# A change to a kernel

A Trainium2 kernel in raw Bass. Each change is traced through the code before it is run; then its result is given, and at the end why.

## The kernel

This version passes the check below. Parts that the changes do not touch are left out, as marked.

~~~python
from contextlib import ExitStack
import numpy as np
import concourse.bass as bass
import concourse.mybir as mybir
F32 = mybir.dt.float32
F32R = mybir.dt.float32r
ALU = mybir.AluOpType
ACT = mybir.ActivationFunctionType
AX = mybir.AxisListType
C, H, W = 64, 56, 56
HW = H * W
G, CPG = 8, 8
EPS = 1e-5
NCH = 7
NX = 4
CH = HW // NCH
EARLY = 8
NT = 25
HALF_KEYS = 24
PAIR = 2 * NT - 1
QC = 392
PIECES = ((0, 3), (3, 6), (6, 8))
NP = len(PIECES)
GROUPS = [range(a, b) for a, b in ((0, 4), (4, 8), (8, 12), (12, 16), (16, 19), (19, 22), (22, 25))]
LAST_GROUPS = GROUPS[:-1] + [range(22, 24), range(24, 25)]
BATCHES = [range(0, 7), range(7, 13), range(13, 19), range(19, 25)]
RING = 10
HALF = 1536
POOL_OF = (2, 2, 2, 2, 2, 1, 0)
POOLED = [t for g, (r, m) in enumerate(zip(GROUPS, POOL_OF)) for t in (r[:m] if g else r[1:1 + m])]
POOLED_IN = 5
LAT = 60
SHARE = 21
CENTRE_FIRST = (3, 4, 5, 0, 1, 2, 6, 7, 8)
SUM = -1
def base(n):
    return PAIR * (n // 2) + (NT - 1) * (n % 2)
def keys_of(n, t):
    return t if n % 2 == 0 else t - 1 if t else HALF_KEYS
def tiles_of(s):
    p, r = divmod(s, PAIR)
    return ([(2 * p, r)] if r < NT else []) + ([(2 * p + 1, r - NT + 1)] if r >= NT - 1 else [])
def groups(n, n_img):
    return LAST_GROUPS if n == n_img - 1 else GROUPS
def group_of(n, t, n_img):
    return next(g for g, r in enumerate(groups(n, n_img)) if t in r)
class Fill:
    def __init__(self, kind, n, i, j, first, last, n_img):
        self.kind, self.n, self.i, self.j, self.first, self.last = kind, n, i, j, first, last
        tiles = BATCHES[i] if kind == "g" else groups(n, n_img)[i]
        width = {"g": 1, "o": 2, "z": 4}[kind]
        tiles = [t for t in tiles if kind != "z" or t not in POOLED]
        if kind == "z" and i == POOLED_IN:
            tiles.append(SUM)
        self.units = [[(t, h) for h in range(width)] for t in tiles]
# ... lines 56 to 70 left out
    fills, ended, cleared = [], {}, {}
# ... lines 72 to 76 left out
    cur, at, mode = None, 0, 0
    cols = {"S": 128, "g": 128, "o": 64, "z": 32}
    def units_at(f, after):
        t, h = f.units[after][0]
        return end_add.get((f.n, POOLED[-1], f.j), inf) + LAT if t == SUM else 0.0
# ... lines 82 to 216 left out
def layer0(nc, ctx, memory, a, x, yd, hld, n_img):
    def sb(name, shape, dt=F32):
        return memory.enter_context(nc.sbuf_tensor("l0_" + name, shape, dt))
    def sem(name):
        return ctx.enter_context(nc.semaphore("l0_" + name))
    X2 = [sb(f"X2{i}", [128, HW]) for i in range(NX)]
    XH = [sb(f"XH{i}", [128, CH], F32R) for i in range(2)]
    XX = [sb(f"XX{i}", [128, CH], F32R) for i in range(4)]
    P2 = [sb(f"P2{i}", [128, 2, CH]) for i in range(3)]
    XB = [sb(f"XB{i}", [128, 4, CH]) for i in range(3)]
    U = [sb(f"U{i}", [128, 4, CH]) for i in range(3)]
    self_ = sb("self", [128, 3, 128])
    sel = sb("sel", [128, 3, 128], F32R)
    R = sb("R", [128, 32])
# ... lines 231 to 235 left out
    WT = sb("WT", [128, 2, 128])
# ... lines 237 to 240 left out
    YO = [sb(f"YO{i}", [128, HW]) for i in range(2)]
    TH = sb("TH", [128, HW // 4])
    HO = [sb(f"HO{i}", [128, HW // 4], F32R) for i in range(2)]
    LO = [sb(f"LO{i}", [128, HW // 4], F32R) for i in range(2)]
    SEL = memory.enter_context(nc.psum_tensor("l0_SEL", [128, 2, 2, 512], F32))
    TY = [memory.enter_context(nc.psum_tensor(f"l0_TY{i}", [128, 512], F32)) for i in range(4)]
    s_c = sem("c")
    s_ld = [sem(f"ld{i}") for i in range(NX)]
    s_st = [sem(f"st{i}") for i in range(2)]
    s_th = sem("th")
    s_hl = [sem(f"hl{i}") for i in range(2)]
    v_w = sem("vw")
    v_wt = sem("vwt")
    p_w = sem("pw")
    p_sel = sem("psel")
    p_t = sem("pt")
    p_y = sem("py")
    a_s = sem("as")
    g_m = sem("gm")
    g_x = sem("gx")
    g_h = sem("gh")
    v_t = sem("vt")
    NU = NCH * n_img
    def t_use(u, j):
        return 4 * u + j + max(0, u - 1)
    def y_use(u):
        return 4 * min(u + 2, NU) + u
    def cols(u):
        return slice((u % NCH) * CH, (u % NCH + 1) * CH)
    def stored(e):
        for n in range(max(0, n_img - 2), n_img):
            e.wait_ge(s_st[n % 2], 64 * (n // 2 + 1))
            e.wait_ge(s_hl[n % 2], 128 * (n // 2 + 1))
    def read(e):
        e.wait_ge(a_s, 3 * NU)
        e.wait_ge(v_t, y_use(NU - 1) + 1)
    def sync(e, early):
        def load(n):
            if n >= NX:
                e.wait_ge(g_x, NCH * (n - NX + 1))
            for b in range(4):
                c = 32 * (b // 2)
                e.dma_start(X2[n % NX][32 * b:32 * b + 32, :], x[n, c:c + 32]).then_inc(s_ld[n % NX], 16)
        def split_out(n):
            e.wait_ge(g_h, 2 * n + 2)
            for part, t in enumerate((HO[n % 2], LO[n % 2])):
                for j in range(4):
                    w = slice(HW // 4 * j, HW // 4 * (j + 1))
                    e.dma_start(hld[n, part, :, w], t[32 * j:32 * j + 32, :].bitcast(F32)).then_inc(s_hl[n % 2], 16)
        load(0)
        for k in range(2):
            e.dma_start(be3[64 * k:64 * k + 64, :, :].rearrange("p m c -> p (m c)"),
                        a["be3"][k].partition_broadcast(64)).then_inc(s_c, 16)
        for dst, src in ((W3[:, :, :], a["W3"]), (W2[:, :, :], a["W2"]), (self_[:, :, :], a["sel"]), (Mm[:, :], a["Mm"])):
            e.dma_start(dst, src).then_inc(s_c, 16)
        for n in range(1, min(NX, n_img)):
            load(n)
        for n in range(n_img):
            e.wait_ge(v_t, y_use(NCH * n + NCH - 1) + 1)
            if n >= 1:
                e.wait_ge(g_h, 2 * n)
            for j in range(4):
                w = slice(HW // 4 * j, HW // 4 * (j + 1))
                for m in range(2):
                    e.dma_start(TH[32 * j + 16 * m:32 * j + 16 * m + 16, :], YO[n % 2][32 * m:32 * m + 16, w])\
                     .then_inc(s_th, 16)
            for m in range(4):
                e.dma_start(yd[n, 16 * m:16 * m + 16], YO[n % 2][32 * m:32 * m + 16, :]).then_inc(s_st[n % 2], 16)
            if n + NX < n_img:
                load(n + NX)
            if n >= 1:
                split_out(n - 1)
            if n == min(EARLY, n_img - 1):
                for i in range(min(2, n_img - 1)):
                    e.wait_ge(s_st[i], 64)
                    e.wait_ge(s_hl[i], 128)
                early()
        split_out(n_img - 1)
        stored(e)
    def gpsimd(e):
        def masked(u):
            n = u // NCH
            if u % NCH == 0:
                e.wait_ge(s_ld[n % NX], 64 * (n // NX + 1))
            if u >= 2:
                e.wait_ge(g_x, u - 1)
            e.tensor_scalar(XH[u % 2][:, :], X2[n % NX][:, cols(u)], vec[:, 1:2], 0.0, ALU.mult, ALU.add)\
             .then_inc(g_m, 1)
        def parts(u):
            e.wait_ge(g_m, u + 1)
            if u >= 4:
                e.wait_ge(p_sel, 3 * (u - 3))
            e.tensor_tensor(XX[u % 4][:, :], X2[(u // NCH) % NX][:, cols(u)], XH[u % 2][:, :].bitcast(F32),
                            ALU.subtract).then_inc(g_x, 1)
        def split(n):
            e.wait_ge(s_th, 128 * (n + 1))
            if n >= 2:
                e.wait_ge(s_hl[n % 2], 128 * (n // 2))
            e.tensor_copy(HO[n % 2][:, :], TH[:, :]).then_inc(g_h, 1)
            e.wait_ge(g_h, 2 * n + 1)
            e.tensor_tensor(LO[n % 2][:, :], TH[:, :], HO[n % 2][:, :].bitcast(F32), ALU.subtract).then_inc(g_h, 1)
        e.wait_ge(s_c, 16 * 12)
        masked(0)
        for u in range(NU):
            if u + 1 < NU:
                masked(u + 1)
            parts(u)
            n, r = divmod(u - 12, NCH)
            if r == 0 and n >= 0:
                split(n)
        for n in range(max(0, (NU - 1 - 12) // NCH + 1), n_img):
            split(n)
    def scalar(e, roots):
        for dst, src in ((W1[:, :, :], a["W1"]), (vec[:, :], a["vec"]), (R[:, :], a["R"]), (bias[:, :], a["bias"])):
            e.dma_start(dst, src).then_inc(s_c, 16)
        for k in range(2):
            e.dma_start(be2[64 * k:64 * k + 64, :, :].rearrange("p m c -> p (m c)"),
                        a["be2"][k].partition_broadcast(64)).then_inc(s_c, 16)
        roots()
        for u in range(NU):
            e.wait_ge(p_sel, 3 * u + 1)
            if u >= 3:
                e.wait_ge(p_t, 2 * (u - 2))
            e.activation(P2[u % 3][:, :, :], SEL[:, (3 * u) % 2, :, 0:CH], ACT.Square, bias=vec[:, 0:1])\
             .then_inc(a_s, 1)
            for k in range(2):
                e.wait_ge(p_sel, 3 * u + 2 + k)
                if u >= 3 and k == 0:
                    e.wait_ge(v_t, t_use(u - 3, 3) + 1)
                e.activation(XB[u % 3][:, k::2, :], SEL[:, (3 * u + 1 + k) % 2, :, 0:CH], ACT.Copy).then_inc(a_s, 1)
    def vector(e):
        k = [0]
        def link(ins):
            ins.then_inc(v_w, 1)
            k[0] += 1
            e.wait_ge(v_w, k[0])
# ... lines 377 to 391 left out
        def outer(u, j):
            e.wait_ge(p_t, 2 * u + j // 2 + 1)
            e.wait_ge(a_s, 3 * u + 2 + j % 2)
            if u >= 3:
                e.wait_ge(p_y, u - 2)
            e.tensor_tensor(U[u % 3][:, j, :], TY[t_use(u, j) % 4][:, 0:CH], XB[u % 3][:, j, :], ALU.mult)\
             .then_inc(v_t, 1)
        def close(u):
            n = u // NCH
            e.wait_ge(p_y, u + 1)
            if u % NCH == 0 and n >= 2:
                e.wait_ge(s_st[n % 2], 64 * (n // 2))
                e.wait_ge(s_th, 128 * (n - 1))
            e.tensor_scalar(YO[n % 2][:, cols(u)], TY[y_use(u) % 4][:, 0:CH], bt[:, 0:1], None, ALU.add)\
             .then_inc(v_t, 1)
        for u in range(NU):
            for j in range(4):
                outer(u, j)
            if u >= 1:
                close(u - 1)
        close(NU - 1)
    def tensor(e):
        def select(u, s):
            i = 3 * u + s
            if s == 0:
                e.wait_ge(g_x, u + 1)
            if i >= 2:
                e.wait_ge(a_s, i - 1)
            for h in range(2):
                r = slice(64 * h, 64 * h + 64)
                ins = e.matmul(SEL[:, i % 2, h, 0:CH], sel[r, s, :], XX[u % 4][r, :], start=True, stop=True)
            ins.then_inc(p_sel, 1)
        def products(u, h):
            if h == 0:
                e.wait_ge(a_s, 3 * u + 1)
            k = t_use(u, 2 * h + 1)
            if k >= 4:
                e.wait_ge(v_t, k - 3)
            for j in range(2):
                r = slice(64 * j, 64 * j + 64)
                ins = e.matmul(TY[t_use(u, 2 * h + j) % 4][:, 0:CH], WT[r, h, :], P2[u % 3][r, h, :],
                               start=True, stop=True)
            ins.then_inc(p_t, 1)
        def sums(u):
            e.wait_ge(v_t, max(t_use(u, 3) + 1, y_use(u) - 3))
            for m in range(4):
                ins = e.matmul(TY[y_use(u) % 4][32 * m:32 * m + 32, 0:CH], R[:, :], U[u % 3][:, m, :],
                               start=True, stop=True)
            ins.then_inc(p_y, 1)
        e.wait_ge(v_wt, 1)
        e.matmul(TY[0][:, 0:256], Mm[:, :], W3[:, :, :].rearrange("p m c -> p (m c)"), start=True, stop=True)\
         .then_inc(p_w, 1)
        for s in range(3):
            select(0, s)
        e.wait_ge(v_wt, 2)
        for u in range(NU):
            ahead = u + 1 < NU
            if ahead:
                select(u + 1, 0)
            products(u, 0)
            if ahead:
                select(u + 1, 1)
            products(u, 1)
            if ahead:
                select(u + 1, 2)
            if u >= 1:
                sums(u - 1)
        sums(NU - 1)
    return sync, gpsimd, scalar, vector, tensor, stored, read
def build(nc, a, out, n_img):
    x = a["x"].rearrange("n c h w -> n c (h w)")
    out = out.rearrange("n c h w -> n c (h w)")
    yd = nc.dram_tensor("yd", (n_img, C, HW), F32, kind="Internal").ap()
    hld = nc.dram_tensor("hld", (n_img, 2, 32, HW), F32, kind="Internal").ap()
    pe_order, dve_order, pool_order, fills, ended, _ = plan(n_img)
    total = PAIR * n_img // 2
    index = {(f.kind, f.n, f.i, f.j): k for k, f in enumerate(fills)}
    ctx = ExitStack()
    with ctx:
        def sb(name, shape, dt=F32):
            return ctx.enter_context(nc.sbuf_tensor("at_" + name, shape, dt))
        def sem(name):
            return ctx.enter_context(nc.semaphore("at_" + name))
        THM = [sb(f"THM{i}", [128, HW], F32R) for i in range(2)]
        THS = sb("THS", [128, 2 * HALF], F32R)
        THL = sb("THL", [128, 2, 128], F32R)
        YT = [sb(f"YT{i}", [65, 896]) for i in range(2)]
        GT = [sb(f"GT{i}", [128, NT, C]) for i in range(2)]
        ZC = sb("ZC", [98, 32])
        MX = sb("MX", [128, 4, NP])
        NM = sb("NM", [128, 4])
        ZS = sb("ZS", [128, 4])
        RZ = sb("RZ", [128, 4])
        ones = sb("ones", [128, 3, 32])
        WG = sb("WG", [65, C])
        bn1 = sb("bn1", [65, 5, C])
        bn2 = sb("bn2", [128, 5])
        bq = sb("bq", [128, 5])
        w9 = sb("w9", [128, 9])
# ... lines 491 to 495 left out
        ACC = sb("ACC", [128, 4, QC])
        ZACC = sb("ZACC", [128, 2, QC])
        OUTB = sb("OUTB", [128, HW // 2])
        CIN = sb("CIN", [128, 30, 58])
        ZB = sb("ZB", [128, 30, 56])
        ZP = sb("ZP", [128, HW])
        last = n_img - 1
        OUTL = GT[1 - last % 2][:, :, :].rearrange("p t c -> p (t c)")[:, 0:HW // 2]
        CINL = ZP[:, 0:30 * 58].rearrange("p (r w) -> p r w", w=58)
        spread = THL[:, :, :].bitcast(F32).rearrange("p i (k c) -> p (i k) c", c=64)
        PS = ctx.enter_context(nc.psum_tensor("at_S", [128, 2, 3, 512], F32))
        AV = [ctx.enter_context(nc.psum_tensor(f"at_AV{i}", [128, 512], F32)) for i in range(2)]
        att = nc.dram_tensor("att", (2, C, HW), F32, kind="Internal").ap()
        zd = nc.dram_tensor("zd", (2, HW), F32, kind="Internal").ap()
        rzd = nc.dram_tensor("rzd", (2, HW), F32, kind="Internal").ap()
        s_c = sem("c")
        s_thm = [sem(f"thm{i}") for i in range(2)]
        s_ths = [sem(f"ths{i}") for i in range(2)]
        s_thl = sem("thl")
        s_yt = [sem(f"yt{i}") for i in range(2)]
# ... lines 516 to 518 left out
        s_ep = sem("ep")
        s_out = sem("out")
        g_ms = sem("gms")
        g_w = sem("gw")
        g_done = sem("gdone")
        g_cl = sem("gcl")
        g_fin = sem("gfin")
        s_ol = sem("ol")
        s_halo = sem("halo")
        v_rl = sem("vrl")
        v_ol = sem("vol")
        v_sc = sem("vsc")
        v_bd = sem("vbd")
        pe_b = sem("peb")
        g_add = sem("gadd")
        a_sq = sem("asq")
        v_w = sem("vw")
        v_wt = sem("vwt")
        v_ms = sem("vms")
        v_nm = sem("vnm")
        v_fin = sem("vfin")
        v_m = sem("vm")
        v_r = sem("vr")
        v_ev = sem("vev")
        v_rc = sem("vrc")
        pe_s = sem("pes")
# ... lines 545 to 548 left out
        def added(n, t, h):
            return 2 * (len(POOLED) * n + POOLED.index(t)) + h + 1
        def ready_at(n):
            return ended[index["o" if n == last else "z", n, len(groups(n, n_img)) - 1, 3 if n == last else 1]]
        def yt_of(k):
            if k in (2, 3):
                return THM[1][0:65, 896 * (k - 2):896 * (k - 1)].bitcast(F32)
            return YT[k % 2][:, :]
        @block.sync
        def _(e):
            def thm(n):
                if n >= 2:
                    e.wait_ge(pe_s, NP * (base(n - 2) + NT))
                elif n == 1:
                    e.wait_ge(pe_f, index["g", 0, 3, 0] + 1)
                for blk in range(4):
                    e.dma_start(THM[n % 2][32 * blk:32 * blk + 32, :].bitcast(F32), hld[n, blk % 2]).then_inc(s_thm[n % 2], 16)
            def ths(n, h):
                lo, hi = (0, HALF) if h == 0 else (HALF, 2 * HALF)
                if n >= 1:
                    e.wait_ge(pe_s, NP * (base(n - 1) + (n - 1) % 2 + (12 if h == 0 else 24)))
                for blk in range(4):
                    e.dma_start(THS[32 * blk:32 * blk + 32, lo:hi].bitcast(F32), hld[n, blk // 2, :, lo:hi])\
                     .then_inc(s_ths[h], 16)
            def thl(n):
                if n >= 2:
                    e.wait_ge(pe_s, NP * (PAIR * (n // 2 - 1) + NT))
                i = n % 2
                for blk in range(4):
                    e.dma_start(THL[32 * blk:32 * blk + 32, i, 64 * i:64 * i + 64].bitcast(F32),
                                hld[n, blk // 2, :, 2 * HALF:]).then_inc(s_thl, 16)
            def yt(n, b):
                k = 4 * n + b
                if k >= 4:
                    k_ = k - 2 if k >= 6 else k - 4
                    e.wait_ge(pe_f, index["g", k_ // 4, k_ % 4, 0] + 1)
                r = BATCHES[b]
                lo, hi = 128 * r[0], min(128 * (r[-1] + 1), HW)
                e.dma_start(yt_of(k)[0:64, 0:hi - lo], yd[n, :, lo:hi]).then_inc(s_yt[k % 2], 16)
            def acc_out(n, kind, i):
                e.wait_ge(v_ev, index[kind, n, len(GROUPS) - 1, i] + 1)
                if kind == "o":
                    for h in range(2):
                        q = 4 * h + i
                        e.dma_start(att[n % 2, :, QC * q:QC * q + QC], ACC[64 * h:64 * h + 64, i, :])\
                         .then_inc(s_acc, 16)
                else:
                    for j in range(4):
                        q = 4 * i + j
                        e.dma_start(zd[n % 2, QC * q:QC * q + QC].rearrange("(o q) -> o q", o=1),
                                    ZACC[32 * j:32 * j + 1, i, :]).then_inc(s_acc, 16)
            def z_in(n):
                e.wait_ge(s_acc, 256 * (n + 1))
                e.dma_start(ZC[:, :], zd[n % 2].rearrange("(p f) -> p f", f=32)).then_inc(s_zc, 16)
            def z_out(n):
                if n == 0:
                    e.wait_ge(g_ms, 9)
                else:
                    e.wait_ge(g_done, n)
                    e.wait_ge(s_out, 32 * n)
                halves = [(slice(64 * h, 64 * h + 64), *((0, 29, 1) if h == 0 else (27, 56, 0)), h) for h in range(2)]
                for p, r0, r1, d0, h in halves:
                    e.dma_start(CIN[p, d0:d0 + 29, 1:57],
                                att[n % 2, :, W * r0:W * r1].rearrange("c (r w) -> c r w", w=W)).then_inc(s_ep, 16)
                    e.dma_start(OUTB[p, :], yd[n, :, HW // 2 * h:HW // 2 * (h + 1)]).then_inc(s_ep, 16)
                e.wait_ge(v_rc, n + 1)
                e.dma_start(rzd[n % 2].rearrange("(p f) -> p f", f=32), ZC[:, :]).then_inc(s_rz, 16)
                e.wait_ge(s_rz, 16 * (n + 1))
                for p, r0, r1, d0, h in halves:
                    e.dma_start(ZB[p, d0:d0 + 29, :].rearrange("p r w -> p (r w)"),
                                rzd[n % 2, W * r0:W * r1].partition_broadcast(64)).then_inc(s_ep, 16)
            def store(n):
                e.wait_ge(g_done, n + 1)
                for h in range(2):
                    e.dma_start(out[n, :, HW // 2 * h:HW // 2 * (h + 1)], OUTB[64 * h:64 * h + 64, :])\
                     .then_inc(s_out, 16)
            def last_in():
                if last:
                    e.wait_ge(pe_f, index["o", last - 1, len(GROUPS) - 1, 3] + 1)
                for h in range(2):
                    e.dma_start(OUTL[64 * h:64 * h + 64, :], yd[last, :, HW // 2 * h:HW // 2 * (h + 1)]).then_inc(s_ol, 16)
            def last_out():
                e.wait_ge(v_bd, 3)
                e.wait_ge(v_sc, 2)
                e.dma_start(CINL[64:128, 0, 1:57], CINL[0:64, 28, 1:57]).then_inc(s_halo, 16)
                e.dma_start(CINL[0:64, 29, 1:57], CINL[64:128, 1, 1:57]).then_inc(s_halo, 16)
                for done, r0, r1 in ((v_fin, 0, SHARE), (g_fin, SHARE, 28)):
                    e.wait_ge(done, 1)
                    for h in range(2):
                        e.dma_start(out[last, :, HW // 2 * h + W * r0:HW // 2 * h + W * r1],
                                    OUTL[64 * h:64 * h + 64, W * r0:W * r1]).then_inc(s_out, 16)
            todo = []
            for n in range(n_img):
                f = base(n)
                if n >= 1:
                    todo.append((f - NT + 1.2, thm, (n,)))
                    todo.append((f - NT + 14, ths, (n, 0)))
                    todo.append((f + 1.1, ths, (n, 1)))
                    for b in range(4):
                        todo.append((ended[index["g", n, b, 0]] - 5 + 0.01 * b, yt, (n, b)))
                if n >= 2:
                    todo.append((f - NT + 15, thl, (n,)))
                r = ready_at(n)
                if n == last:
                    todo.append((r + 15, last_out, ()))
                    continue
                for kind, m in (("o", 4), ("z", 2)):
                    for i in range(m):
                        todo.append((ended[index[kind, n, len(GROUPS) - 1, i]] + 1, acc_out, (n, kind, i)))
                todo.append((r + 1.5, z_in, (n,)))
                todo.append((r + 4, z_out, (n,)))
                todo.append((ready_at(n + 1) + 3.9 if n + 1 < last else r + 24, store, (n,)))
                if n + 1 == last:
                    todo.append((r + 8, last_in, ()))
            def early():
                e.wait_ge(g_ms, 7)
                thm(0)
                for h in range(2):
                    ths(0, h)
                for n in range(min(2, n_img)):
                    thl(n)
                e.wait_ge(v_ms, 3)
                for b in range(4):
                    yt(0, b)
            l0_sync(e, early)
            for _, f, args in sorted(todo, key=lambda v: v[0]):
                f(*args)
            e.wait_ge(s_out, 32 * n_img + 32)
        @block.gpsimd
        def _(e):
            e.memset(ones[:, 0, :], 1.0).then_inc(g_ms, 1)
            e.memset(ones[:, 1:3, :], 0.0).then_inc(g_ms, 1)
            e.wait_ge(g_ms, 2)
            for i in range(2):
                used, rest = (slice(64 * i, 64 * i + 64), slice(64 - 64 * i, 128 - 64 * i))
                e.memset(ones[used, 1 + i, :], 1.0).then_inc(g_ms, 1)
                e.memset(GT[i][rest, HALF_KEYS, :], 0.0).then_inc(g_ms, 1)
                e.wait_ge(g_ms, 4 + 2 * i)
            e.memset(THL[:, :, :].bitcast(F32), 0.0).then_inc(g_ms, 1)
            l0_gpsimd(e)
            l0_stored(e)
            e.memset(CIN[:, :, :], 0.0).then_inc(g_ms, 1)
            e.memset(ZB[:, :, :], 0.0).then_inc(g_ms, 1)
            k = [0]
            def link(ins):
                ins.then_inc(g_w, 1)
                k[0] += 1
                e.wait_ge(g_w, k[0])
            O3 = OUTB[:, :].rearrange("p (r w) -> p r w", w=W)
            T3 = ZB[:, 1:29, :]
            def add(n, t, h):
                s = base(n) + t
                v = ring[:, s % RING, HW // 2 * h:HW // 2 * (h + 1)]
                z = ZP[:, HW // 2 * h:HW // 2 * (h + 1)]
                e.wait_ge(a_p2, s + 1)
                if n == last and t == POOLED[0] and h == 0:
                    if n:
                        e.wait_ge(pe_s, NP * (base(n - 1) + NT))
                    e.memset(spread[:, :, :], 0.0).then_inc(g_cl, 1)
                    e.wait_ge(g_cl, 1)
                    for j in range(4):
                        e.memset(spread[32 * j:32 * j + 1, j, :], 1.0).then_inc(g_cl, 1)
                        e.wait_ge(g_cl, 2 + j)
                if t == POOLED[0]:
                    if n:
                        e.wait_ge(pe_f, index["z", n - 1, POOLED_IN, h] + 1)
                    e.tensor_copy(z, v).then_inc(g_add, 1)
                else:
                    e.wait_ge(g_add, added(n, t, h) - 2)
                    e.tensor_tensor(z, z, v, ALU.add).then_inc(g_add, 1)
            def convolve(n, step):
                v, part = divmod(step - 2, 2)
                i, j = divmod(v, 3)
                if step == 0:
                    e.wait_ge(s_ep, 96 * (n + 1))
                    link(e.tensor_tensor(CIN[:, :, 1:57], CIN[:, :, 1:57], ZB[:, :, :], ALU.mult))
                elif step == 1:
                    link(e.tensor_scalar(OUTB[:, :], OUTB[:, :], 1.0, bq[:, 4:5], ALU.mult, ALU.add))
                elif part == 0:
                    link(e.tensor_scalar(T3, CIN[:, i:i + 28, j:j + 56], w9[:, v:v + 1], 0.0, ALU.mult, ALU.add))
                elif v < 8:
                    link(e.tensor_tensor(O3, O3, T3, ALU.add))
                else:
                    e.tensor_tensor(O3, O3, T3, ALU.add).then_inc(g_done, 1)
            def last_rows():
                O3 = OUTL.rearrange("p (r w) -> p r w", w=W)[:, SHARE:28, :]
                T3 = ZB[:, 0:28 - SHARE, :]
                if last:
                    e.wait_ge(g_done, last)
                e.wait_ge(v_ol, 1)
                e.wait_ge(v_bd, 3)
                e.wait_ge(v_sc, 4)
                for k_, v in enumerate(CENTRE_FIRST):
                    i, j = divmod(v, 3)
                    if k_ == 3:
                        e.wait_ge(s_halo, 32)
                    link(e.tensor_scalar(T3, CINL[:, SHARE + i:28 + i, j:j + 56], w9[:, v:v + 1], 0.0, ALU.mult, ALU.add))
                    ins = e.tensor_tensor(O3, O3, T3, ALU.add)
                    if k_ < 8:
                        link(ins)
                ins.then_inc(g_fin, 1)
            e.wait_ge(v_wt, 1)
            for what, n, i in pool_order:
                if what == "add":
                    add(*n, i)
                else:
                    convolve(n, i)
            last_rows()
        @block.scalar
        def _(e):
            for dst, src in ((bn1[:, 0:4, :].rearrange("p a c -> p (a c)"), a["bn1"].partition_broadcast(65)),
                             (bn1[0:64, 4, :], a["wg"]), (bn2[:, 0:4], a["bn2"]), (w9[:, :], a["w9"])):
                e.dma_start(dst, src).then_inc(s_c, 16)
            def roots():
                e.wait_ge(v_w, 2)
                e.activation(bn1[:, 3, :], bn1[:, 3, :], ACT.Sqrt).then_inc(a_sq, 1)
                e.activation(bn2[:, 3:4], bn2[:, 3:4], ACT.Sqrt).then_inc(a_sq, 1)
            l0_scalar(e, roots)
            def first(s):
                i = s % 4
                e.wait_ge(v_nm, s + 1)
                if s >= 4:
                    e.wait_ge(v_r, s - 3)
                v = ring[:, s % RING, :]
                e.activation(v, v, ACT.Exp, bias=NM[:, i:i + 1], accum_out=ZS[:, i:i + 1]).then_inc(a_p1, 1)
            def second(s):
                i = s % 4
                e.wait_ge(v_r, s + 1)
                v = ring[:, s % RING, :]
                e.activation(v, v, ACT.Exp, scale=RZ[:, i:i + 1]).then_inc(a_p2, 1)
            for s in range(total + 1):
                if s < total:
                    first(s)
                if s >= 1:
                    second(s - 1)
        @block.vector
        def _(e):
            k = [0]
            def link(ins):
                ins.then_inc(v_w, 1)
                k[0] += 1
                e.wait_ge(v_w, k[0])
            for i in range(2):
                e.memset(YT[i][64:65, :], 1.0).then_inc(v_ms, 1)
            e.memset(THM[1][64:65, 0:2 * 896].bitcast(F32), 1.0).then_inc(v_ms, 1)
            e.wait_ge(s_c, 16 * 4)
            link(e.tensor_scalar(bn1[:, 3, :], bn1[:, 3, :], EPS, None, ALU.add))
            link(e.tensor_scalar(bn2[:, 3:4], bn2[:, 3:4], EPS, None, ALU.add))
            e.wait_ge(a_sq, 2)
            link(e.reciprocal(bn1[:, 3, :], bn1[:, 3, :]))
            link(e.tensor_tensor(bn1[:, 0, :], bn1[:, 0, :], bn1[:, 3, :], ALU.mult))
            link(e.tensor_tensor(bn1[:, 2, :], bn1[:, 2, :], bn1[:, 0, :], ALU.mult))
            link(e.tensor_tensor(WG[0:64, :], bn1[0:64, 4, :], bn1[0:64, 0, :], ALU.mult))
            link(e.tensor_tensor(WG[64:65, :], bn1[64:65, 1, :], bn1[64:65, 2, :], ALU.subtract))
            link(e.reciprocal(bq[:, 0:1], bn2[:, 3:4]))
            link(e.tensor_tensor(bq[:, 1:2], bn2[:, 0:1], bq[:, 0:1], ALU.mult))
            link(e.tensor_tensor(bq[:, 2:3], bn2[:, 2:3], bq[:, 1:2], ALU.mult))
            link(e.tensor_tensor(bq[:, 4:5], bn2[:, 1:2], bq[:, 2:3], ALU.subtract))
            e.tensor_scalar(w9[:, :], w9[:, :], bq[:, 1:2], float(W) / float(H), ALU.mult, ALU.mult)\
             .then_inc(v_wt, 1)
            l0_vector(e)
            def piece(k):
# ... lines 811 to 814 left out
                if s >= RING and c == 0:
                    for m, u in tiles_of(s - RING):
                        e.wait_ge(pe_f, index["z", m, group_of(m, u, n_img), 1] + 1)
                        if u in POOLED:
                            e.wait_ge(g_add, added(m, u, 1))
# ... lines 820 to 824 left out
            def negmax(s):
                i = s % 4
                e.wait_ge(v_m, NP * (s + 1))
                if s >= 4:
                    e.wait_ge(a_p1, s - 3)
                e.tensor_reduce(NM[:, i:i + 1], MX[:, i, :], axis=AX.X, op=ALU.max, negate=True)\
                 .then_inc(v_nm, 1)
            def recip(s):
                i = s % 4
                e.wait_ge(a_p1, s + 1)
                if s >= 4:
                    e.wait_ge(a_p2, s - 3)
                e.reciprocal(RZ[:, i:i + 1], ZS[:, i:i + 1]).then_inc(v_r, 1)
            def shares(n):
                e.wait_ge(s_zc, 16 * (n + 1))
                e.reciprocal(ZC[:, :], ZC[:, :]).then_inc(v_rc, 1)
            def last_recip(i):
                e.wait_ge(v_ev, index["z", last, len(groups(last, n_img)) - 1, i] + 1)
                e.reciprocal(ZACC[:, i, :], ZACC[:, i, :]).then_inc(v_rl, 1)
            def last_rows():
                O3 = OUTL.rearrange("p (r w) -> p r w", w=W)[:, 0:SHARE, :]
                e.wait_ge(s_ol, 32)
                e.wait_ge(pe_f, index["z", last, POOLED_IN, 1] + 1)
                e.tensor_scalar(OUTL, OUTL, bq[:, 4:5], None, ALU.add).then_inc(v_ol, 1)
                for r in (CINL[:, 0, :], CINL[:, 29, :], CINL[:, 1:29, 0:58:57]):
                    e.memset(r, 0.0).then_inc(v_bd, 1)
                for k_ in (0, 3, 1, 2):
                    e.wait_ge(pe_b, k_ + 1)
                    if k_ == 0:
                        e.wait_ge(v_ev, len(fills))
                    e.tensor_tensor(CINL[:, 1 + 7 * k_:8 + 7 * k_, 1:57], ACC[:, k_, :].rearrange("p (r w) -> p r w", w=W),
                                    PS[:, k_ // 3, k_ % 3, 0:QC].rearrange("p (r w) -> p r w", w=W), ALU.mult)\
                     .then_inc(v_sc, 1)
                e.wait_ge(v_bd, 3)
                e.wait_ge(v_sc, 4)
                e.wait_ge(v_ol, 1)
                for k_, v in enumerate(CENTRE_FIRST):
                    i, j = divmod(v, 3)
                    if k_ == 3:
                        e.wait_ge(s_halo, 32)
                    ins = e.scalar_tensor_tensor(out=O3, in0=CINL[:, i:i + SHARE, j:j + 56], scalar=w9[:, v:v + 1],
                                                 in1=O3, op0=ALU.mult, op1=ALU.add)
                    if k_ < 8:
                        link(ins)
                ins.then_inc(v_fin, 1)
            def evacuate(f):
                fl, src = fills[f], AV[f % 2]
                e.wait_ge(pe_f, f + 1)
                if fl.kind == "g":
                    r = BATCHES[fl.i]
                    full = [t for t in r if t != HALF_KEYS]
                    h = 64 * (fl.n % 2)
                    spans = [(slice(0, 128), full[0], len(full))] + [(slice(h, h + 64), HALF_KEYS, 1)] * (HALF_KEYS in r)
                    for p, t0, m in spans:
                        o = t0 - r[0]
                        v = src[p, 64 * o:64 * (o + m)].rearrange("p (t c) -> p t c", c=64)
                        ins = e.tensor_scalar(GT[fl.n % 2][p, t0:t0 + m, :], v, 0.0, 6.0, ALU.max, ALU.min)
                elif fl.kind == "o":
                    v = ACC[:, fl.j, :]
                    if fl.i == 0:
                        if fl.n >= 1:
                            e.wait_ge(s_acc, 256 * fl.n)
                        else:
                            l0_stored(e)
                        ins = e.tensor_copy(v, src[:, 0:QC])
                    else:
                        ins = e.tensor_tensor(v, src[:, 0:QC], v, ALU.add)
                else:
                    v = ZACC[:, fl.j, :]
                    if fl.i == 0:
                        if fl.n >= 1:
                            e.wait_ge(s_acc, 256 * fl.n)
                        else:
                            l0_stored(e)
                        ins = e.tensor_copy(v, src[:, 0:QC])
                    else:
                        ins = e.tensor_tensor(v, src[:, 0:QC], v, ALU.add)
                ins.then_inc(v_ev, 1)
            acts = {"M": piece, "nm": negmax, "r": recip, "ev": evacuate}
            for n in range(last):
                late = dve_order.index(("ev", index["z", n, len(GROUPS) - 1, 1])) + 14
                dve_order.insert(late, ("rc", n))
            for i in range(2):
                end = dve_order.index(("ev", index["z", last, len(groups(last, n_img)) - 1, i])) + 1
                dve_order.insert(end, ("rl", i))
            acts["rc"] = shares
            acts["rl"] = last_recip
            for what, *args in dve_order:
                acts[what](*args)
            last_rows()
        @block.tensor
        def _(e):
            def scores(k):
                s, c = divmod(k, NP)
                of = tiles_of(s)
                for n, t in of:
                    if t == 0 and c == 0:
                        e.wait_ge(s_thm[n % 2], 64 * (n // 2 + 1))
                    if keys_of(n, t) in (0, 12) and c == 0:
                        e.wait_ge(s_ths[keys_of(n, t) // 12], 64 * (n + 1))
                if len(of) == 2 and c == 0:
                    e.wait_ge(s_thl, 128 * (of[0][0] // 2 + 1))
                if k >= 2:
                    e.wait_ge(v_m, k - 1)
                a_, b = PIECES[c]
                for j in range(a_, b):
                    for i, (n, t) in enumerate(of):
                        q = 128 * keys_of(n, t)
                        own = THS[:, q:q + 128] if len(of) == 1 else THL[:, i, :]
                        ins = e.matmul(PS[:, k % 2, j - a_, 0:QC], own, THM[n % 2][:, QC * j:QC * j + QC],
                                       start=(i == 0), stop=(i == len(of) - 1))
                ins.then_inc(pe_s, 1)
            def unit(f, i):
# ... lines 938 to 942 left out
                if i == 0:
                    if f >= 2:
                        e.wait_ge(v_ev, f - 1)
                    if fl.kind == "g":
                        if fl.n == 0 and fl.i == 0:
# ... lines 948 to 950 left out
                    else:
                        e.wait_ge(a_p2, base(fl.n) + groups(fl.n, n_img)[fl.i][-1] + 1)
                        e.wait_ge(v_ev, index["g", fl.n, 3, 0] + 1)
                slot = (base(fl.n) + t) % RING
                part = 0 if t == SUM or keys_of(fl.n, t) != HALF_KEYS else 1 + fl.n % 2
                for _, j in fl.units[i]:
# ... lines 957 to 966 left out
                    else:
                        q = QC * (4 * fl.j + j)
                        v = ZP[:, q:q + QC] if t == SUM else ring[:, slot, q:q + QC]
                        ins = e.matmul(dst[32 * j:32 * j + 32, 0:QC], ones[:, part, :], v,
                                       start=(i == 0), stop=(i == len(fl.units) - 1))
                if i == len(fl.units) - 1:
                    ins.then_inc(pe_f, 1)
            l0_tensor(e)
            l0_read(e)
            e.wait_ge(g_ms, 7)
            e.wait_ge(v_ms, 3)
            for what, f, i in pe_order:
                if what == "S":
                    scores(f)
                else:
                    unit(f, i)
            e.wait_ge(g_cl, 5)
            e.wait_ge(v_m, NP * total)
            e.wait_ge(v_rl, 2)
            for k in range(4):
                for h in range(2):
# ... lines 988 to 992 left out
    one = len(pairs) + 8
# ... lines 994 to 1025 left out
def lay_out(inputs):
# ... lines 1027 to 1042 left out
    def rows(v):
        return np.repeat(v, 8).reshape(2, 2, 128).transpose(1, 0, 2).reshape(2, 256)
    def gapped(v):
        return np.concatenate([np.asarray(v).reshape(4, 16), np.zeros((4, 16), f)], 1).reshape(128)
# ... lines 1047 to 1050 left out
    bn2 = np.stack([np.tile(vec[k], 2) for k in ("gamma2", "beta2", "mean2", "var2")], 1)
    w9 = np.asarray(inputs["L1_conv_w_dw"]).reshape(C, 9)
# ... lines 1053 to 1060 left out
def program(nc, arrays):
    a = {}
    for name, v in arrays.items():
        a[name] = nc.dram_tensor(f"in_{name}", v.shape, mybir.dt.from_np(v.dtype), kind="ExternalInput").ap()
    n_img = arrays["x"].shape[0]
    out = nc.dram_tensor("out_0", (n_img, C, H, W), F32, kind="ExternalOutput").ap()
    build(nc, a, out, n_img)
def kernel(**inputs):
    import concourse.bacc as bacc
    from concourse.bass_utils import run_bass_kernel_spmd
    arrays = {k: np.ascontiguousarray(v) for k, v in lay_out(inputs).items()}
    nc = bacc.Bacc("TRN2", target_bir_lowering=False, num_devices=1, dynamic_dma_scratch_size=1024)
    program(nc, arrays)
    r = run_bass_kernel_spmd(nc, [{f"in_{k}": v for k, v in arrays.items()}], core_ids=[0])
    return r.results[0]["out_0"]
~~~

## The check

Each version is built for the chip and then run in the instruction-level simulator with its race detector on. The run must end, and the outputs must be finite and agree with the reference within bounds. A version can fail by a data race, a semaphore race, a deadlock, NaN or inf, wrong values, a read of memory that it has not written, or a refusal by the build. The simulator fills memory that was never written with NaN and refuses most reads of bytes that still belong to an earlier tile.

## Change 1, to the kernel above

~~~diff
--- before.py
+++ after.py
@@ -15,6 +15,7 @@
 NX = 4
 CH = HW // NCH
 EARLY = 8
+SPLIT_AT = 14
 NT = 25
 HALF_KEYS = 24
 PAIR = 2 * NT - 1
@@ -30,7 +31,6 @@
 POOLED = [t for g, (r, m) in enumerate(zip(GROUPS, POOL_OF)) for t in (r[:m] if g else r[1:1 + m])]
 POOLED_IN = 5
 LAT = 60
-SHARE = 21
 CENTRE_FIRST = (3, 4, 5, 0, 1, 2, 6, 7, 8)
 SUM = -1
 def base(n):
@@ -245,6 +245,7 @@
     SEL = memory.enter_context(nc.psum_tensor("l0_SEL", [128, 2, 2, 512], F32))
     TY = [memory.enter_context(nc.psum_tensor(f"l0_TY{i}", [128, 512], F32)) for i in range(4)]
     s_c = sem("c")
+    s_l0 = sem("lfirst")
     s_ld = [sem(f"ld{i}") for i in range(NX)]
     s_st = [sem(f"st{i}") for i in range(2)]
     s_th = sem("th")
@@ -262,9 +263,9 @@
     v_t = sem("vt")
     NU = NCH * n_img
     def t_use(u, j):
-        return 4 * u + j + max(0, u - 1)
+        return 4 * u + j + 2 * max(0, (u - 1) // 2)
     def y_use(u):
-        return 4 * min(u + 2, NU) + u
+        return 4 * min(u - u % 2 + 3, NU) + u
     def cols(u):
         return slice((u % NCH) * CH, (u % NCH + 1) * CH)
     def stored(e):
@@ -278,22 +279,25 @@
         def load(n):
             if n >= NX:
                 e.wait_ge(g_x, NCH * (n - NX + 1))
+            w = slice(0 if n else CH, HW)
             for b in range(4):
                 c = 32 * (b // 2)
-                e.dma_start(X2[n % NX][32 * b:32 * b + 32, :], x[n, c:c + 32]).then_inc(s_ld[n % NX], 16)
+                e.dma_start(X2[n % NX][32 * b:32 * b + 32, w], x[n, c:c + 32, w]).then_inc(s_ld[n % NX], 16)
         def split_out(n):
             e.wait_ge(g_h, 2 * n + 2)
             for part, t in enumerate((HO[n % 2], LO[n % 2])):
                 for j in range(4):
                     w = slice(HW // 4 * j, HW // 4 * (j + 1))
                     e.dma_start(hld[n, part, :, w], t[32 * j:32 * j + 32, :].bitcast(F32)).then_inc(s_hl[n % 2], 16)
-        load(0)
+        for b in range(4):
+            c = 32 * (b // 2)
+            e.dma_start(X2[0][32 * b:32 * b + 32, 0:CH], x[0, c:c + 32, 0:CH]).then_inc(s_l0, 16)
         for k in range(2):
             e.dma_start(be3[64 * k:64 * k + 64, :, :].rearrange("p m c -> p (m c)"),
                         a["be3"][k].partition_broadcast(64)).then_inc(s_c, 16)
         for dst, src in ((W3[:, :, :], a["W3"]), (W2[:, :, :], a["W2"]), (self_[:, :, :], a["sel"]), (Mm[:, :], a["Mm"])):
             e.dma_start(dst, src).then_inc(s_c, 16)
-        for n in range(1, min(NX, n_img)):
+        for n in range(min(NX, n_img)):
             load(n)
         for n in range(n_img):
             e.wait_ge(v_t, y_use(NCH * n + NCH - 1) + 1)
@@ -310,17 +314,19 @@
                 load(n + NX)
             if n >= 1:
                 split_out(n - 1)
-            if n == min(EARLY, n_img - 1):
-                for i in range(min(2, n_img - 1)):
+            if EARLY <= n < EARLY + 2 * len(early) and (n - EARLY) % 2 == 0:
+                for i in range(2):
                     e.wait_ge(s_st[i], 64)
                     e.wait_ge(s_hl[i], 128)
-                early()
+                early[(n - EARLY) // 2]()
         split_out(n_img - 1)
         stored(e)
     def gpsimd(e):
         def masked(u):
             n = u // NCH
-            if u % NCH == 0:
+            if u == 0:
+                e.wait_ge(s_l0, 64)
+            elif u % NCH == (n == 0):
                 e.wait_ge(s_ld[n % NX], 64 * (n // NX + 1))
             if u >= 2:
                 e.wait_ge(g_x, u - 1)
@@ -345,10 +351,10 @@
             if u + 1 < NU:
                 masked(u + 1)
             parts(u)
-            n, r = divmod(u - 12, NCH)
+            n, r = divmod(u - SPLIT_AT, NCH)
             if r == 0 and n >= 0:
                 split(n)
-        for n in range(max(0, (NU - 1 - 12) // NCH + 1), n_img):
+        for n in range(max(0, (NU - 1 - SPLIT_AT) // NCH + 1), n_img):
             split(n)
     def scalar(e, roots):
         for dst, src in ((W1[:, :, :], a["W1"]), (vec[:, :], a["vec"]), (R[:, :], a["R"]), (bias[:, :], a["bias"])):
@@ -407,8 +413,10 @@
         for u in range(NU):
             for j in range(4):
                 outer(u, j)
-            if u >= 1:
+            if u >= 2 and u % 2 == 0:
+                close(u - 2)
                 close(u - 1)
+        close(NU - 2)
         close(NU - 1)
     def tensor(e):
         def select(u, s):
@@ -454,8 +462,10 @@
             products(u, 1)
             if ahead:
                 select(u + 1, 2)
-            if u >= 1:
+            if u >= 2 and u % 2 == 0:
+                sums(u - 2)
                 sums(u - 1)
+        sums(NU - 2)
         sums(NU - 1)
     return sync, gpsimd, scalar, vector, tensor, stored, read
 def build(nc, a, out, n_img):
@@ -522,19 +532,18 @@
         g_w = sem("gw")
         g_done = sem("gdone")
         g_cl = sem("gcl")
-        g_fin = sem("gfin")
+        g_yt = sem("gyt")
         s_ol = sem("ol")
         s_halo = sem("halo")
-        v_rl = sem("vrl")
         v_ol = sem("vol")
         v_sc = sem("vsc")
+        v_rl = sem("vrl")
         v_bd = sem("vbd")
         pe_b = sem("peb")
         g_add = sem("gadd")
         a_sq = sem("asq")
         v_w = sem("vw")
         v_wt = sem("vwt")
-        v_ms = sem("vms")
         v_nm = sem("vnm")
         v_fin = sem("vfin")
         v_m = sem("vm")
@@ -632,11 +641,12 @@
                 e.wait_ge(v_sc, 2)
                 e.dma_start(CINL[64:128, 0, 1:57], CINL[0:64, 28, 1:57]).then_inc(s_halo, 16)
                 e.dma_start(CINL[0:64, 29, 1:57], CINL[64:128, 1, 1:57]).then_inc(s_halo, 16)
-                for done, r0, r1 in ((v_fin, 0, SHARE), (g_fin, SHARE, 28)):
-                    e.wait_ge(done, 1)
+                for part in range(2):
+                    e.wait_ge(v_fin, part + 1)
                     for h in range(2):
-                        e.dma_start(out[last, :, HW // 2 * h + W * r0:HW // 2 * h + W * r1],
-                                    OUTL[64 * h:64 * h + 64, W * r0:W * r1]).then_inc(s_out, 16)
+                        lo = HW // 4 * part
+                        e.dma_start(out[last, :, HW // 2 * h + lo:HW // 2 * h + lo + HW // 4],
+                                    OUTL[64 * h:64 * h + 64, lo:lo + HW // 4]).then_inc(s_out, 16)
             todo = []
             for n in range(n_img):
                 f = base(n)
@@ -660,16 +670,19 @@
                 todo.append((ready_at(n + 1) + 3.9 if n + 1 < last else r + 24, store, (n,)))
                 if n + 1 == last:
                     todo.append((r + 8, last_in, ()))
-            def early():
+            def first_keys(h):
+                for blk in range(2 * h, 2 * h + 2):
+                    e.dma_start(THM[0][32 * blk:32 * blk + 32, :].bitcast(F32), hld[0, blk % 2]).then_inc(s_thm[0], 16)
+            def shared_keys():
                 e.wait_ge(g_ms, 7)
-                thm(0)
-                for h in range(2):
-                    ths(0, h)
-                for n in range(min(2, n_img)):
+                for n in range(2):
                     thl(n)
-                e.wait_ge(v_ms, 3)
-                for b in range(4):
+            def first_y(h):
+                e.wait_ge(g_yt, 3)
+                for b in range(2 * h, 2 * h + 2):
                     yt(0, b)
+            early = [lambda: first_keys(0), lambda: first_keys(1), lambda: ths(0, 0), lambda: ths(0, 1),
+                     shared_keys, lambda: first_y(0), lambda: first_y(1)]
             l0_sync(e, early)
             for _, f, args in sorted(todo, key=lambda v: v[0]):
                 f(*args)
@@ -685,6 +698,9 @@
                 e.memset(GT[i][rest, HALF_KEYS, :], 0.0).then_inc(g_ms, 1)
                 e.wait_ge(g_ms, 4 + 2 * i)
             e.memset(THL[:, :, :].bitcast(F32), 0.0).then_inc(g_ms, 1)
+            for i in range(2):
+                e.memset(YT[i][64:65, :], 1.0).then_inc(g_yt, 1)
+            e.memset(THM[1][64:65, 0:2 * 896].bitcast(F32), 1.0).then_inc(g_yt, 1)
             l0_gpsimd(e)
             l0_stored(e)
             e.memset(CIN[:, :, :], 0.0).then_inc(g_ms, 1)
@@ -730,30 +746,12 @@
                     link(e.tensor_tensor(O3, O3, T3, ALU.add))
                 else:
                     e.tensor_tensor(O3, O3, T3, ALU.add).then_inc(g_done, 1)
-            def last_rows():
-                O3 = OUTL.rearrange("p (r w) -> p r w", w=W)[:, SHARE:28, :]
-                T3 = ZB[:, 0:28 - SHARE, :]
-                if last:
-                    e.wait_ge(g_done, last)
-                e.wait_ge(v_ol, 1)
-                e.wait_ge(v_bd, 3)
-                e.wait_ge(v_sc, 4)
-                for k_, v in enumerate(CENTRE_FIRST):
-                    i, j = divmod(v, 3)
-                    if k_ == 3:
-                        e.wait_ge(s_halo, 32)
-                    link(e.tensor_scalar(T3, CINL[:, SHARE + i:28 + i, j:j + 56], w9[:, v:v + 1], 0.0, ALU.mult, ALU.add))
-                    ins = e.tensor_tensor(O3, O3, T3, ALU.add)
-                    if k_ < 8:
-                        link(ins)
-                ins.then_inc(g_fin, 1)
             e.wait_ge(v_wt, 1)
             for what, n, i in pool_order:
                 if what == "add":
                     add(*n, i)
                 else:
                     convolve(n, i)
-            last_rows()
         @block.scalar
         def _(e):
             for dst, src in ((bn1[:, 0:4, :].rearrange("p a c -> p (a c)"), a["bn1"].partition_broadcast(65)),
@@ -788,9 +786,6 @@
                 ins.then_inc(v_w, 1)
                 k[0] += 1
                 e.wait_ge(v_w, k[0])
-            for i in range(2):
-                e.memset(YT[i][64:65, :], 1.0).then_inc(v_ms, 1)
-            e.memset(THM[1][64:65, 0:2 * 896].bitcast(F32), 1.0).then_inc(v_ms, 1)
             e.wait_ge(s_c, 16 * 4)
             link(e.tensor_scalar(bn1[:, 3, :], bn1[:, 3, :], EPS, None, ALU.add))
             link(e.tensor_scalar(bn2[:, 3:4], bn2[:, 3:4], EPS, None, ALU.add))
@@ -841,32 +836,34 @@
             def last_recip(i):
                 e.wait_ge(v_ev, index["z", last, len(groups(last, n_img)) - 1, i] + 1)
                 e.reciprocal(ZACC[:, i, :], ZACC[:, i, :]).then_inc(v_rl, 1)
-            def last_rows():
-                O3 = OUTL.rearrange("p (r w) -> p r w", w=W)[:, 0:SHARE, :]
+            def last_prepare():
                 e.wait_ge(s_ol, 32)
+                e.tensor_scalar(OUTL, OUTL, bq[:, 4:5], None, ALU.add).then_inc(v_ol, 1)
                 e.wait_ge(pe_f, index["z", last, POOLED_IN, 1] + 1)
-                e.tensor_scalar(OUTL, OUTL, bq[:, 4:5], None, ALU.add).then_inc(v_ol, 1)
                 for r in (CINL[:, 0, :], CINL[:, 29, :], CINL[:, 1:29, 0:58:57]):
                     e.memset(r, 0.0).then_inc(v_bd, 1)
+            def last_rows():
+                e.wait_ge(v_ev, len(fills))
                 for k_ in (0, 3, 1, 2):
                     e.wait_ge(pe_b, k_ + 1)
-                    if k_ == 0:
-                        e.wait_ge(v_ev, len(fills))
                     e.tensor_tensor(CINL[:, 1 + 7 * k_:8 + 7 * k_, 1:57], ACC[:, k_, :].rearrange("p (r w) -> p r w", w=W),
                                     PS[:, k_ // 3, k_ % 3, 0:QC].rearrange("p (r w) -> p r w", w=W), ALU.mult)\
                      .then_inc(v_sc, 1)
                 e.wait_ge(v_bd, 3)
                 e.wait_ge(v_sc, 4)
                 e.wait_ge(v_ol, 1)
-                for k_, v in enumerate(CENTRE_FIRST):
-                    i, j = divmod(v, 3)
-                    if k_ == 3:
-                        e.wait_ge(s_halo, 32)
-                    ins = e.scalar_tensor_tensor(out=O3, in0=CINL[:, i:i + SHARE, j:j + 56], scalar=w9[:, v:v + 1],
-                                                 in1=O3, op0=ALU.mult, op1=ALU.add)
-                    if k_ < 8:
-                        link(ins)
-                ins.then_inc(v_fin, 1)
+                for part in range(2):
+                    r = 14 * part
+                    O3 = OUTL.rearrange("p (r w) -> p r w", w=W)[:, r:r + 14, :]
+                    for k_, v in enumerate(CENTRE_FIRST):
+                        i, j = divmod(v, 3)
+                        if k_ == 3:
+                            e.wait_ge(s_halo, 32)
+                        ins = e.scalar_tensor_tensor(out=O3, in0=CINL[:, r + i:r + i + 14, j:j + 56], scalar=w9[:, v:v + 1],
+                                                     in1=O3, op0=ALU.mult, op1=ALU.add)
+                        if k_ < 8:
+                            link(ins)
+                    ins.then_inc(v_fin, 1)
             def evacuate(f):
                 fl, src = fills[f], AV[f % 2]
                 e.wait_ge(pe_f, f + 1)
@@ -904,10 +901,12 @@
             for n in range(last):
                 late = dve_order.index(("ev", index["z", n, len(GROUPS) - 1, 1])) + 14
                 dve_order.insert(late, ("rc", n))
-            for i in range(2):
-                end = dve_order.index(("ev", index["z", last, len(groups(last, n_img)) - 1, i])) + 1
-                dve_order.insert(end, ("rl", i))
+            dve_order.insert(dve_order.index(("ev", index["z", last, len(groups(last, n_img)) - 1, 0])), ("lp",))
             acts["rc"] = shares
+            acts["lp"] = last_prepare
+            g = len(groups(last, n_img)) - 1
+            dve_order.insert(dve_order.index(("ev", index["z", last, g, 1])) + 1, ("rl", 0))
+            dve_order.insert(dve_order.index(("ev", index["o", last, g, 1])) + 1, ("rl", 1))
             acts["rl"] = last_recip
             for what, *args in dve_order:
                 acts[what](*args)
@@ -974,7 +973,7 @@
             l0_tensor(e)
             l0_read(e)
             e.wait_ge(g_ms, 7)
-            e.wait_ge(v_ms, 3)
+            e.wait_ge(g_yt, 3)
             for what, f, i in pe_order:
                 if what == "S":
                     scores(f)
~~~

### Trace

1. The hunks in order.
- `SPLIT_AT = 14` added, `SHARE` removed; semaphore `s_l0` added.
- `t_use`, `y_use`: new numbering of `TY` banks and `v_t` counts.
- `load`: image 0 loads columns `CH:HW` on `s_ld[0]`; columns `0:CH` load separately on `s_l0`.
- `early` becomes seven calls, at n = 8, 10, ..., 20.
- `masked`: waits on `s_l0` at u = 0, on `s_ld[0]` at u = 1.
- `split(n)` runs after `parts(7n+14)`.
- `close` and `sums` run in pairs at even u.
- `g_fin`, `v_ms` removed, `g_yt` added.
- `last_out` stores two quarters per half on `v_fin`.
- `first_keys`, `shared_keys`, `first_y` added.
- `YT` and `THM[1]` memsets move to gpsimd; gpsimd `last_rows` removed.
- Vector: `last_prepare`, a two-part `last_rows`, new positions for `lp` and `rl`.
- Tensor waits on `g_yt`.

2. Image count. `n_img` comes from inputs that are not printed. `total = PAIR * n_img // 2` pairs the images, so n_img and NU = 7·n_img are even. All seven `early` calls need n_img ≥ 21; a smaller count leaves waits such as `s_yt` unmet. The printed lines do not settle this, so it stays open.

3. Numbering against vector order. The vector issues outer(0) as counts 0–3, outer(1) 4–7, outer(2) 8–11, close(0) 12, close(1) 13, outer(3) 14–17, outer(4) 18–21, close(2) 22, close(3) 23. The formulas give t_use(2,0) = 8, t_use(3,0) = 14, t_use(4,0) = 18, t_use(5,0) = 24, y_use(0) = 12, y_use(1) = 13, y_use(2) = 22, y_use(3) = 23. At the end, t_use(NU-1,3) = 5NU-3, y_use(NU-2) = 5NU-2, y_use(NU-1) = 5NU-1. Tensor order products(0..2), sums(0), sums(1), products(3) follows the same sequence. Use k waits `v_t ≥ k-3`, the read of use k-4 in the same bank. The numbering agrees.

4. `U` ring of three. `outer(3, j)` waits `p_y ≥ 1` (sums(0), issued after products(2)). `outer(4, j)` needs sums(1), also issued. `outer(5, j)` needs sums(2), issued after products(4). sums(2) waits `max(12, 19)` = 19, which is outer(4,0), needing only `p_y ≥ 2` and `p_t ≥ 9`. No cycle exists in this ring.

5. Scalar against tensor. For u = 5 the scalar waits `v_t ≥ t_use(2,3)+1` = 12 and `p_t ≥ 6`, both earlier work. At u = 4 the tensor's select(5,2) waits `a_s ≥ 16` (Square of 5), and select(6,0) waits `a_s ≥ 17` (XB of 5, needing outer(2)). Every dependency points backward.

6. Does the later `split` block the sync loop? Sync trip n waits `g_h ≥ 2n`, that is split(n-1), after parts(7n+7). masked(7n+8) runs before it and needs image n+1, loaded in trip n-3. parts(7n+7) waits `p_sel ≥ 3(7n+4)`, from image n. close at the start of image n waits `s_st` and `s_th ≥ 128(n-1)` from trip n-2. split(n) waits `s_hl[n%2]` from split_out(n-2), issued in trip n-1, which needs split(n-2). `load(n+4)` waits `g_x ≥ 7(n+1)`, already passed. For odd n, close(7n+6) follows outer(7n+8), in image n+1; for even n the same holds. The tail loop starts at (7·n_img-15)//7+1 = n_img-2, and the main loop's last split is n_img-3. Every image is split once.

7. First load. masked(0) and parts(0) read columns 0:448 after `s_l0 ≥ 64`, four DMAs of 16. masked(1): `1 % 7 == True` holds, so it waits `s_ld[0] ≥ 64`. For n ≥ 1 the test is `u % NCH == False`, true at the image start. `s_ld[0]` still gains 64 per image, and load(4) sits behind `g_x ≥ 7`.

8. `early` reads of `hld` and `yd`. Before each call stand `e.wait_ge(s_st[i], 64)` and `e.wait_ge(s_hl[i], 128)`. Images 2 and 3 increment the same semaphores only after waits on those values (`close`, `split`), so the first 64 and 128 belong to images 0 and 1. `first_keys` gives four DMAs, 64 on `s_thm[0]`, matching `scores`. `thl(0)`, `thl(1)` follow `g_ms ≥ 7`. `first_y` follows `g_yt ≥ 3`, and its DMAs write rows 0:64 while the memsets write row 64. thm(1) overwrites `THM[1]` row 64 after `pe_f`, which follows the tensor's `g_yt` wait.

9. Moved memsets. GpSimd writes SBUF at partition 64, the start partition it already uses in `ones[used, ...]`. They carry their own semaphore, so the `g_ms` thresholds 7 and 9 keep their meaning.

10. `last_prepare`. It now sits before the evacuation of z(last, g, 0). `s_ol ≥ 32` comes from `last_in`, queued at r+8 of image last-1; later sync entries do not gate it. `pe_f ≥ index["z", last, 5, 1]+1` names group 5, while g = 7. Same-image fills of group 5 are expected to precede it, but `plan` is left out. The `CINL` memsets write `ZP` after that wait, which covers the SUM matmuls and, through them, the pooled adds.

11. `rl` positions. `("rl", 0)` follows ev z(last,7,1). Both z evacuations precede it if z0 precedes z1, and its wait on `v_ev` closes the read of `ZACC[:, 0]`. `("rl", 1)` follows ev o(last,7,1) but waits `v_ev ≥ index["z", last, 7, 1]+1`, an increment made by the vector engine itself. Is that evacuation earlier in `dve_order`? `ready_at` reads `"o" if n == last ... 3 if n == last else 1`: for ordinary images z1 ends the image, for the last image o3 does. So for the last image the order differs, and z fills come before at least o3. Whether they come before o1 is decided in `plan`, lines 56–216, which are not printed. The printed lines show no cycle. Later o evacuations touch `ACC` and `AV`, not `ZACC`.

12. Does the tail collide in PSUM? Earlier reciprocals let the tensor's spread matmuls (after `v_rl ≥ 2`, `v_m ≥ NP*total`) write `PS` while the vector evacuates o2, o3 from `AV`. These are different tensors and banks. `last_rows` reads `ACC` after `v_ev ≥ len(fills)` and `PS` after `pe_b`.

13. Two-part `last_rows`. Part 0 covers rows 0:14 and reads `CINL` rows up to 16; part 1 covers rows 14:28 and reads up to row 30 = r+2+14, inside 30. Fourteen rows of 56 are 784 = HW//4, matching `lo`. Part 1 writes `OUTL` columns 784:1568 while the DMA after `v_fin ≥ 1` reads 0:784. `link` orders each accumulate within a part. Taps 3, 4, 5 read rows 1:29, clear of the halo rows 0 and 29; the others wait `s_halo ≥ 32`. Four stores add 64, so `s_out` ends at 32(n_img-1)+64 = 32·n_img+32.

14. Removed gpsimd block. Its `g_done ≥ last` wait guarded `ZB` as scratch, no longer used there; `store` still waits `g_done`. The semaphore count is unchanged: two removed, two added.

15. Weighing. No printed line yields a certain fault. Two points remain open: n_img ≥ 21 and the place of z(last,7,1) before o(last,7,1); either, if false, would hang. The riskiest new access is the paired reuse of `TY`, closed by `e.wait_ge(v_t, max(t_use(u, 3) + 1, y_use(u) - 3))` and the numbering of step 3. The forecast is a pass, with deadlock the next most likely outcome.

Verdict before the run: it passes the check (chance of passing: 72 in 100).

### Result

The version failed with a data race.

~~~text
RaceCondition: Serialization hazard (Pool instruction with Q7 core 4 writing SBUF partitions 64-79 then Pool instruction with Q7 core 0 writing SBUF partitions 64-79): the earlier instruction is Pool instruction #11 and engine Pool is only synchronized with Pool instructions through #10 when the current instruction issues; two Q7 cores both reading, or both writing, the same 16 SBUF partitions at the same time can corrupt data and hang the Pool engine (seen on trn2 hardware). Make the Pool engine wait for the earlier instruction's completion before it issues the current one.
Earlier instruction:
I-3077 :  PL Memset wait:S[at_gms]>=6 out=[dt.float32@at_THL_set:[[256, 128], [1, 256]]] mode=Const constant=0  update:S[at_gms]++1
Current instruction:
I-3078 :  PL Memset out=[dt.float32@at_YT0_set+57344:[[896, 1], [1, 896]]] mode=Const constant=1065353216  update:S[at_gyt]++1
~~~

## Trying a fix

The message says Pool instruction #11, the 128-partition `THL` memset, can still run when the first `YT` memset issues. In `THL`, which starts at partition 0, Q7 core 4 writes partitions 64-79. `YT[0][64:65, :]` starts at partition 64, so core 0 writes there. The last wait, `g_ms` >= 6, covers only the instructions through #10. Moving the memsets from vector to gpsimd set this off.

The same slip follows: `masked(0)` writes all 128 partitions of `XH`, core 4 on 64-79, after the `THM[1]` memset by core 0, with only `s_c` waited. A repair can wait for `g_ms` 7 before the three memsets and `g_yt` 3 after them. Those three share start partition 64 and need no waits between them. Waits here keep the memsets on gpsimd.

~~~diff
--- before.py
+++ after.py
@@ -699,7 +699,9 @@
                 e.wait_ge(g_ms, 4 + 2 * i)
             e.memset(THL[:, :, :].bitcast(F32), 0.0).then_inc(g_ms, 1)
+            e.wait_ge(g_ms, 7)
             for i in range(2):
                 e.memset(YT[i][64:65, :], 1.0).then_inc(g_yt, 1)
             e.memset(THM[1][64:65, 0:2 * 896].bitcast(F32), 1.0).then_inc(g_yt, 1)
+            e.wait_ge(g_yt, 3)
             l0_gpsimd(e)
             l0_stored(e)
~~~

Before the `THL` memset `g_ms` has six increments, so 7 is exactly its completion; three memsets raise `g_yt` to 3 before `masked(0)`. Both waits rest on earlier Pool work alone, so neither can deadlock, and no count or allocation changes. The remaining risk is a fault hidden behind this early stop: the image count, the order of the last fills in the left-out `plan`, or the reordered tail. The printed lines show no such fault, so a pass is likely. Chance of passing: 85 in 100.

The patched version passed the check.

The run confirms that the two waits close the reported hazard; the patched version was not run on a chip. The patch cures the fault and gives up only Pool's freedom to run past these memsets. Neither wait was tested alone, so the need for `g_yt` 3 rests on the message's rule and not on a run. "With only `s_c` waited" is false: `masked(0)` also has `e.wait_ge(s_l0, 64)`, though neither semaphore counts Pool work.

## Why change 1 failed

The deciding rule comes from the message: two Q7 cores must not both read, or both write, the same 16 partitions at once, even where no byte is shared. The Trainium skill's "GPSIMD Engine Reference" says that consecutive Pool instructions are no barrier between cores. In the passing kernel the row-64 memsets ran on the vector engine, and the `THL` memset was followed by 128-partition work. The message reports corruption and hangs on trn2.

The trace in hindsight. Step 9 went wrong by what it left out. It says, truly, "GpSimd writes SBUF at partition 64, the start partition it already uses in `ones[used, ...]`." It checked operand legality and semaphore counts, and asked for no order between memsets to different tensors on one queue. It never looked at the neighbouring Pool instruction.

The printed code showed the pattern. The `ones[used, ...]` memsets it cited are fenced by `e.wait_ge(g_ms, 2)` and `e.wait_ge(g_ms, 4 + 2 * i)`, and the single-partition `spread` memsets by waits on `g_cl`. The moved memsets had no such wait.

Step 4 says that outer(4,0) needs "only `p_y ≥ 2` and `p_t ≥ 9`". It also waits `a_s ≥ 14`, the first `XB` copy of unit 4, which needs only earlier vector and tensor work, so its conclusion stands.

Step 6 has a miscount: for odd n, close(7n+6) follows outer(7n+7), not outer(7n+8), which holds for even n. Both lie in image n+1, so its conclusion stands.

Step 12 speaks of "Earlier reciprocals", but the change moves them later: `("rl", 0)` from behind the evacuation of z(last,7,0) to behind that of z(last,7,1), and `("rl", 1)` from there to behind that of o(last,7,1). Its conclusion rests on `PS` and `AV` being different tensors, so it stands.

Step 15's "No printed line yields a certain fault" is false: the printed memsets of `THL` and `YT[0]`, with no wait between them, are the fault.

The two possible hangs of step 15, the image count and the place of `("rl", 1)`, are unchanged in the patched version, whose simulator run ended.

To carry over. When an instruction is moved onto GpSimd, compare its start partition and range with the Pool instructions before and after it. Where the ranges overlap but start differently, look for a wait on the earlier one's completion, even if the tensors differ.
